# Static numbering of the shared statistics PSUM bank, and reworked waits for the squares, softmax denominators and head weights in the attention phase

A Trainium2 kernel in raw Bass for eight cores, reviewed for correctness before it was run.

## The reference

~~~python
import numpy as np
import jax
import jax.numpy as jnp
def _softmax(x, axis=-1):
    return jax.nn.softmax(x, axis=axis)
def _gelu(x):
    return jax.nn.gelu(x, approximate=True)
def _silu(x):
    return jax.nn.silu(x)
def _sigmoid(x):
    return jax.nn.sigmoid(x)
def _layernorm(x, axis=-1, eps=1e-5):
    m = jnp.mean(x, axis=axis, keepdims=True)
    v = jnp.var(x, axis=axis, keepdims=True)
    return (x - m) / jnp.sqrt(v + eps)
def _scatter_add(tgt, idx, src, axis=0):
    return tgt.at[idx].add(src)
def _segment_sum(src, seg, n):
    return jax.ops.segment_sum(src, seg, n)
kernel_name = 'mk_sandwich_d1_jaxref_2048_765626'
def setup_inputs(seed: int = 0):
    np.random.seed(seed)
    _w = jnp.asarray
    def _L0_attn_setup():
        import jax, jax.numpy as jnp
        import numpy as np
        D_MODEL = 2048
        N_HEADS = 16
        HEAD_DIM = D_MODEL // N_HEADS
        B, T = (2, 2048)
        key = jax.random.key(seed)
        ks = jax.random.split(key, 9)
        s = 0.02
        x = jax.random.normal(ks[0], (B, T, D_MODEL), dtype=jnp.float32)
        Wq = jax.random.normal(ks[1], (N_HEADS, D_MODEL, HEAD_DIM), dtype=jnp.float32) * s
        bq = jax.random.normal(ks[2], (N_HEADS, HEAD_DIM), dtype=jnp.float32) * s
        Wk = jax.random.normal(ks[3], (N_HEADS, D_MODEL, HEAD_DIM), dtype=jnp.float32) * s
        bk = jax.random.normal(ks[4], (N_HEADS, HEAD_DIM), dtype=jnp.float32) * s
        Wv = jax.random.normal(ks[5], (N_HEADS, D_MODEL, HEAD_DIM), dtype=jnp.float32) * s
        bv = jax.random.normal(ks[6], (N_HEADS, HEAD_DIM), dtype=jnp.float32) * s
        Wo = jax.random.normal(ks[7], (D_MODEL, D_MODEL), dtype=jnp.float32) * s
        bo = jax.random.normal(ks[8], (D_MODEL,), dtype=jnp.float32) * s
        return {'x': x, 'Wq': Wq, 'bq': bq, 'Wk': Wk, 'bk': bk, 'Wv': Wv, 'bv': bv, 'Wo': Wo, 'bo': bo}
    _L0_attn_in = _L0_attn_setup()
    def _L0_ffn_setup():
        import jax, jax.numpy as jnp
        import numpy as np
        EPS = 1e-07
        def per_token_quant_int8(x, eps=EPS):
            absmax = jnp.max(jnp.abs(x), axis=-1, keepdims=True)
            scale = jnp.maximum(absmax, eps) / 127.0
            q = jnp.clip(jnp.round(x / scale), -128, 127).astype(jnp.int8)
            return (q, scale)
        key = jax.random.key(seed)
        k1, k2, k3, k4 = jax.random.split(key, 4)
        B, S, IN, OUT = (4, 4096, 2048, 2048)
        x = jax.random.normal(k1, (B, S, IN), dtype=jnp.float32)
        weight = jax.random.randint(k2, (OUT, IN), -127, 128, dtype=jnp.int32).astype(jnp.int8)
        w_scale = jax.random.uniform(k3, (OUT, 1), dtype=jnp.float32) * 0.01 + 0.0001
        bias = jax.random.normal(k4, (OUT,), dtype=jnp.float32)
        return {'x': x, 'weight': weight, 'w_scale': w_scale, 'bias': bias}
    _L0_ffn_in = _L0_ffn_setup()
    _d = {
        "L0_attn_x": _L0_attn_in["x"],
        "L0_attn_Wq": _L0_attn_in["Wq"],
        "L0_attn_bq": _L0_attn_in["bq"],
        "L0_attn_Wk": _L0_attn_in["Wk"],
        "L0_attn_bk": _L0_attn_in["bk"],
        "L0_attn_Wv": _L0_attn_in["Wv"],
        "L0_attn_bv": _L0_attn_in["bv"],
        "L0_attn_Wo": _L0_attn_in["Wo"],
        "L0_attn_bo": _L0_attn_in["bo"],
        "L0_ffn_weight": _L0_ffn_in["weight"],
        "L0_ffn_w_scale": _L0_ffn_in["w_scale"],
        "L0_ffn_bias": _L0_ffn_in["bias"],
    }
    _x0 = _d["L0_attn_x"]
    _d["L0_attn_x"] = jax.random.normal(jax.random.fold_in(jax.random.key(seed), 1), (4, 4096, 2048), dtype=_x0.dtype)
    del _x0
    return _d
def reference(L0_attn_x, L0_attn_Wq, L0_attn_bq, L0_attn_Wk, L0_attn_bk, L0_attn_Wv, L0_attn_bv, L0_attn_Wo, L0_attn_bo, L0_ffn_weight, L0_ffn_w_scale, L0_ffn_bias):
    def _L0_attn_ref(x, Wq, bq, Wk, bk, Wv, bv, Wo, bo):
        import jax, jax.numpy as jnp
        import numpy as np
        D_MODEL = 2048
        N_HEADS = 16
        HEAD_DIM = D_MODEL // N_HEADS
        B, T = (2, 2048)
        Bn, Tn, C = x.shape
        H, _, D = Wq.shape
        scale = D ** (-0.5)
        q = jnp.einsum('btc,hcd->bhtd', x, Wq) + bq[None, :, None, :]
        k = jnp.einsum('btc,hcd->bhtd', x, Wk) + bk[None, :, None, :]
        v = jnp.einsum('btc,hcd->bhtd', x, Wv) + bv[None, :, None, :]
        scores = jnp.einsum('bhtd,bhsd->bhts', q, k) * scale
        neg = jnp.finfo(scores.dtype).min
        causal = jnp.triu(jnp.full((Tn, Tn), neg, dtype=scores.dtype), k=1)
        probs = jax.nn.softmax(scores + causal, axis=-1)
        y = jnp.einsum('bhts,bhsd->bhtd', probs, v)
        y = y.transpose(0, 2, 1, 3).reshape(Bn, Tn, H * D)
        return y @ Wo + bo
    def _L0_ffn_ref(x, weight, w_scale, bias):
        import jax, jax.numpy as jnp
        import numpy as np
        EPS = 1e-07
        def per_token_quant_int8(x, eps=EPS):
            absmax = jnp.max(jnp.abs(x), axis=-1, keepdims=True)
            scale = jnp.maximum(absmax, eps) / 127.0
            q = jnp.clip(jnp.round(x / scale), -128, 127).astype(jnp.int8)
            return (q, scale)
        q, in_scale = per_token_quant_int8(x)
        acc = jnp.einsum('bsk,nk->bsn', q, weight, preferred_element_type=jnp.int32)
        out = acc.astype(jnp.float32) * in_scale * w_scale[:, 0] + bias
        return out.astype(jnp.float16)
    x = L0_attn_x
    x = x + _layernorm(_L0_attn_ref(_layernorm(x, axis=-1), L0_attn_Wq, L0_attn_bq, L0_attn_Wk, L0_attn_bk, L0_attn_Wv, L0_attn_bv, L0_attn_Wo, L0_attn_bo), axis=-1)
    x = x + _layernorm(_L0_ffn_ref(_layernorm(x, axis=-1), L0_ffn_weight, L0_ffn_w_scale, L0_ffn_bias), axis=-1)
    return x
~~~

## The kernel before

This version failed with a data race:

~~~text
RaceCondition: Single-core race (core 0)
WRITE(sqk_88) without proper synchronization with prior op READ(sqk_88) which is PE instruction #1650, but this WRITE is only synchronized with PE instructions through #1633.
Prior Instruction I-3159 :  PE Matmult out=[dt.float32@ps_set+2560:[[4096, 32], [1, 512]]] in=[dt.bfloat16@sqk_88_set:[[2048, 128], [1, 512]], dt.bfloat16@ones_47_set:[[128, 128], [1, 32]]] start_tensor_calc=True stop_tensor_calc=True tile_size=(128, 32) tile_position=(0, 0) 
Current Instruction I-21547 : DVE TensorTensor out=[dt.bfloat16@sqk_88_set:[[2048, 128], [1, 512]]] in=[dt.bfloat16@kT0_83_set:[[4096, 128], [1, 512]], dt.bfloat16@kT0_83_set:[[4096, 128], [1, 512]]] op=AluOpType.mult  update:S[sq_ok]++1
~~~

Parts that the change does not touch are left out, as marked.

~~~python
import contextlib
import numpy as np
import ml_dtypes
import concourse.bass as bass
import concourse.mybir as mybir
from concourse.bass_utils import run_bass_kernel_spmd
F32 = mybir.dt.float32
BF16 = mybir.dt.bfloat16
I8 = mybir.dt.int8
ALU = mybir.AluOpType
AF = mybir.ActivationFunctionType
AX = mybir.AxisListType
LN_EPS = 1e-5
Q_EPS = 1e-7
ROUND = 12582912.0
T, C, H, D = 4096, 2048, 16, 128
NK = T // 128
NQ = NK // 2
KC = C // 128
NG = 4
SCALE = float(D) ** -0.5
NKCH = NK // 4
NQCH = NQ // 4
LAG = 3
RP = 12
JOBS = [("q", 0)] + [("k", c) for c in (7, 6, 5, 4, 0, 1, 2, 3)] + [("q", 1), ("q", 2), ("q", 3)]
NJ = len(JOBS)
JOB_OF = {job: j for j, job in enumerate(JOBS)}
LAST_K = JOB_OF[("k", 3)]
def key_list(c):
    full = [(s, 0, None) for s in range(4 * c)] + [(NQ + s, 0, None) for s in range(4 * c)]
    diag = []
    for i in range(4):
        diag.append((4 * c + i, i, "tri"))
        diag.append((NQ + 4 * c + i, i, "oth"))
    return full + diag
KEYS = [key_list(c) for c in range(NQCH)]
FIRST = [0]
for _c in range(NQCH):
    FIRST.append(FIRST[-1] + len(KEYS[_c]))
N = FIRST[NQCH]
GROUPS = [2] + [4] * (NQCH - 1)
def chunk_of(i):
    c = max(k for k in range(NQCH) if FIRST[k] <= i)
    return c, i - FIRST[c]
MASKS = [0]
for _i in range(N):
    _c, _v = chunk_of(_i)
    MASKS.append(MASKS[-1] + (KEYS[_c][_v][2] is not None))
NM = MASKS[N]
NB = N // 4
def filler(i):
    return min(16 * NJ, (16 * NJ * i + N - 3) // (N - 2))
def done_step(j):
    return next(i for i in range(N) if filler(i + 1) >= 16 * j + 16)
def bound_kind(j):
    kind, c = JOBS[j]
    if kind == "q":
        return ("q", c)
    before = [x for x in JOBS[:j + 1] if x[0] == "k"]
    return ("k", len(before) // 4 - 1) if len(before) % 4 == 0 else None
DONE = [done_step(j) for j in range(NJ)]
BOUND_AT = {DONE[j] + 3: j for j in range(NJ) if bound_kind(j)}
COMB_AT = [FIRST[c + 1] - 1 + LAG + 4 for c in range(NQCH)]
def bound_due(g):
    for h in (g // N + 1, g // N):
        i = g - (h - 1) * N
        if 1 <= h < H and i in BOUND_AT:
            return h, BOUND_AT[i]
    return None
def comb_due(g, late=0):
    g -= late
    for h in (g // N, g // N - 1):
        i = g - h * N
        if 0 <= h < H and i in COMB_AT:
            return h, COMB_AT.index(i)
    return None
J_KQ0 = 2 * NK
J_V2 = J_KQ0 + NJ
J_B = J_V2 + 2 * NK
def kq_job(h, j):
    return J_KQ0 + j if h == 0 else J_B + (h - 1) * NJ + j
def v_seq(g, t):
    return 2 * t + g if g < 2 else g * NK + t
SEMS = (["const_in", "cst", "wqk0", "wqk1"]
        + ["wv%d%d" % (s, k) for s in range(2) for k in range(4)]
        + ["x_in%d" % i for i in range(3)]
        + ["bn_a", "ve_a", "sd_a", "rs_a", "nm_a", "ln_a", "tp_mm", "tp_ev"]
        + ["job_mm", "job_ev"] + ["vs%d" % i for i in range(4)] + ["vl0", "vl1"]
        + ["sq_ok", "misc_mm", "misc_rd", "kr_ok", "km_ok", "qm_ok", "bt_ok", "pw_ok", "negb_ok"]
        + ["s_mm", "exp_ok", "mask_ok", "pv_mm", "den_mm", "hi_ok", "lo_ok", "rec_ok", "y_ev"]
        + ["ys%d" % i for i in range(4)]
        + ["wo%d" % i for i in range(4)] + ["w8%d" % i for i in range(4)]
        + ["cc_in", "bo_in", "bo_a", "bo_ok", "yj0", "yj1", "xc0", "xc1", "xc2"]
        + ["o_mm", "bn_c", "mv_c", "ve_c", "sd_c", "rs_c", "nm_c", "ln2", "x1_ok", "ln3",
           "am_ok", "sc_ok", "rc_ok", "qt_ok", "qn_ok", "qx0", "qx1", "f_mm", "f_ev", "fb_ok",
           "ln4", "res_ok", "out0", "out1", "out2"])
class Seen:
    def __init__(self, eng, sems):
        self.eng, self.sems, self.top = eng, sems, {}
    def wait_ge(self, name, value):
        if value > self.top.get(name, 0):
            self.top[name] = value
            self.eng.wait_ge(self.sems[name], value)
def build_nc():
# ... lines 106 to 108 left out
    def dram(name, shape, dtype, kind=None):
        return (nc.dram_tensor(name, shape, dtype, kind=kind) if kind else
                nc.dram_tensor(name, shape, dtype)).ap()
# ... lines 112 to 126 left out
    with contextlib.ExitStack() as top:
        S = {k: top.enter_context(nc.semaphore(k)) for k in SEMS}
        base = 8448
        area = base + 2 * KC * T
        KB = 1024
        def at(name, shape, dtype, off):
            return nc.alloc_sbuf_tensor_at(name, shape, dtype, offset=off)
        xT = at("xT", [128, KC * T], BF16, base)
        small = area
# ... lines 136 to 151 left out
        km = at("km", [128, 2], F32, small + 2016)
        qm = at("qm", [128, NQCH], F32, small + 2048)
        bt = at("bt", [128, 1], F32, small + 2080)
        pw = at("pw", [128, 1], F32, small + 2112)
        half = at("half", [128, 1], F32, small + 2144)
        negb = at("negb", [128, 2 * NQCH], F32, small + 2176)
        d_am = at("d_am", [128, 1], F32, small + 2208)
        r127 = at("r127", [128, 1], F32, small + 2240)
# ... lines 160 to 164 left out
        A = area + 3 * KB
# ... lines 166 to 169 left out
        bvb = at("bvb", [128, C], F32, A + 68 * KB)
        wqk = [at("wqk0", [128, 2, KC, 128], BF16, A + 76 * KB),
               at("wqk1", [128, 2, KC, 128], BF16, A + 68 * KB)]
        v_sb = [at("v_sb%d" % p, [128, NK, 128], BF16, A + 8 * KB * p) for p in range(2)]
        kT = [at("kT0", [128, T], BF16, A + 32 * KB), at("kT1", [128, T], BF16, A + 16 * KB)]
        qT = [at("qT0", [128, NQ * 128], BF16, A + 40 * KB),
# ... lines 176 to 179 left out
        P = at("P", [128, RP, 512], BF16, A + 49 * KB)
        hi = at("hi", [128, 512], BF16, A + 61 * KB)
        lo = at("lo", [128, 512], BF16, A + 62 * KB)
        rb = at("rb", [128, 512], F32, A + 64 * KB)
        x1 = [at("x1_0", [128, C], F32, A), at("x1_1", [128, C], F32, A + 8 * KB),
              at("x1_2", [128, C], F32, A + 16 * KB)]
# ... lines 186 to 195 left out
        with nc.psum_tensor("tp", [128, 4, 1024], BF16) as tp:
            pass
        ps = top.enter_context(nc.psum_tensor("ps", [128, 8, 512], F32))
        S_BANK, Y_BANK, DEN, MISC, JOB = 0, 2, 4, 5, 6
# ... lines 200 to 212 left out
        def sync_program(sp):
# ... lines 214 to 218 left out
            def load_x(t):
                if t >= 3:
                    w.wait_ge("ln_a", t - 2)
                sp.dma_start(out=xin[:, t % 3, :], in_=x_seq[t * 128:(t + 1) * 128, :]
                             ).then_inc(S["x_in%d" % (t % 3)], 16)
            def store_v(g, t, job):
                n = v_seq(g, t)
                w.wait_ge("job_ev", job + 1)
                sp.dma_start(out=v_g[g, t * 128:(t + 1) * 128, :], in_=vst[:, n % 4, :]
                             ).then_inc(S["vs%d" % (n % 4)], 16)
            load_x(0)
            load_x(1)
            sp.dma_start(out=bvb[:, :], in_=bv_b).then_inc(S["const_in"], 16)
            load_x(2)
            for t in range(NK):
                if t + 3 < NK:
                    load_x(t + 3)
                for g in range(2):
                    store_v(g, t, 2 * t + g)
            for g in range(2, 4):
                for t in range(NK):
                    store_v(g, t, J_V2 + (g - 2) * NK + t)
                if g == 2:
                    load_v(sp, w, 0)
                    load_v(sp, w, 1)
            for h in range(H):
                if h >= 1 and h + 1 < H:
                    load_v(sp, w, h + 1)
                if h == H - 1:
                    w.wait_ge("job_mm", J_B + (H - 1) * NJ)
                    sp.dma_start(out=wsc[:, :], in_=wsc_b).then_inc(S["cc_in"], 16)
                    sp.dma_start(out=fb[:, :], in_=fbias_b).then_inc(S["cc_in"], 16)
                    w.wait_ge("pv_mm", (H - 1) * N)
                    sp.dma_start(out=bof[0:1, :], in_=bo_row).then_inc(S["bo_in"], 16)
                    sp.dma_start(out=bof[32:33, :], in_=bo_row).then_inc(S["bo_in"], 16)
                for c in range(NQCH):
                    n = h * NQCH + c
                    w.wait_ge("y_ev", n + 1)
                    sp.dma_start(
# ... lines 258 to 275 left out
            load_y(1)
            w.wait_ge("y_ev", H * NQCH)
            load_xc(0)
            load_xc(1)
# ... lines 280 to 293 left out
            for i in range(3):
                w.wait_ge("out%d" % i, 16 * len(range(i, NQ, 3)))
        def load_v(sp, w, h):
            g, p = h // 4, h % 2
            for i in range(4):
                last = max(v_seq(min(g, 1), NK - 1) if g < 2 else v_seq(g, NK - 1), 0)
                w.wait_ge("vs%d" % i, 16 * len([n for n in range(last + 1) if n % 4 == i]))
            if h < 2:
                w.wait_ge("job_mm", J_V2 + NK)
            else:
                w.wait_ge("pv_mm", (h - 1) * N)
            sp.dma_start(out=v_sb[p][:, :, :],
# ... lines 306 to 311 left out
        def gpsimd_program(g):
# ... lines 313 to 318 left out
            def load_wqk(h):
                p = 0 if h == 0 else (h - 1) % 2
                if h == 1:
                    w.wait_ge("job_mm", J_V2)
                if h == 2:
                    w.wait_ge("job_ev", J_B)
                    for i in range(4):
                        w.wait_ge("vs%d" % i, 16 * NK)
                if h >= 3:
                    w.wait_ge("job_mm", J_B + (h - 2) * NJ)
                g.dma_start(out=wqk[p][:, 0, :, :], in_=wq_p[h, :, :]).then_inc(S["wqk%d" % p], 16)
                g.dma_start(out=wqk[p][:, 1, :, :], in_=wk_p[h, :, :]).then_inc(S["wqk%d" % p], 16)
            def bound(h, c):
                n = h * NQCH + c
                w.wait_ge("qm_ok", n + 1)
                w.wait_ge("km_ok", 4 * (h + 1))
                if n >= 1:
                    w.wait_ge("pw_ok", n)
                g.tensor_tensor(bt[:, :], qm[:, c:c + 1], km[:, h % 2:h % 2 + 1], ALU.mult
                                ).then_inc(S["bt_ok"], 1)
                w.wait_ge("bt_ok", n + 1)
                if n >= 1:
                    w.wait_ge("negb_ok", n)
                g.tensor_tensor(pw[:, :], bt[:, :], half[:, :], ALU.pow).then_inc(S["pw_ok"], 1)
                w.wait_ge("pw_ok", n + 1)
                if h >= 2:
                    w.wait_ge("exp_ok", (h - 1) * N)
                s = (h % 2) * NQCH + c
                g.tensor_scalar(negb[:, s:s + 1], pw[:, :], -SCALE, None, ALU.mult
                                ).then_inc(S["negb_ok"], 1)
            for k in range(4):
                load_wv(0, k)
# ... lines 351 to 357 left out
            w.wait_ge("cst", 1)
            for c in range(NQCH):
                bound(0, c)
            load_wqk(1)
            for h in range(H):
                if h + 2 < H:
                    load_wqk(h + 2)
                if h + 1 == H - 1:
                    for n in range(4):
                        w.wait_ge("job_mm", kq_job(H - 1, JOB_OF[("k", 7 - n)]) + 1)
                        o = (7 - n) * KC * 512
                        for k in range(4):
# ... lines 370 to 372 left out
                if h + 1 < H:
                    for c in range(NQCH):
                        bound(h + 1, c)
            w.wait_ge("job_mm", J_B + (H - 1) * NJ)
            for n in range(4):
                o = (3 - n) * KC * 512
                g.dma_start(out=xT[:, o:o + KC * 512], in_=w8_p[n, :, :]
                            ).then_inc(S["w8%d" % n], 16)
            w.wait_ge("cc_in", 32)
            for j in range(NQ):
                w.wait_ge("f_ev", 4 * j + 4)
                g.tensor_tensor(fo[:, :], fo[:, :], fb[:, :], ALU.add).then_inc(S["fb_ok"], 1)
        def tensor_program(pe):
            w = Seen(pe, S)
            misc = [0]
            def transposes(t):
                w.wait_ge("ln_a", t + 1)
                for u in (2 * t, 2 * t + 1):
                    if u >= 4:
                        w.wait_ge("tp_ev", u - 3)
                    for k in range(8):
                        kc = (u % 2) * 8 + k
                        mm = pe.transpose(tp[:, u % 4, k * 128:(k + 1) * 128],
                                          xln[:, t % 2, kc * 128:(kc + 1) * 128], ident[:, :])
                    mm.then_inc(S["tp_mm"], 1)
            def open_job(job):
                if job >= 2:
                    w.wait_ge("job_ev", job - 1)
                return JOB + job % 2
            def v_job(grp, t, job):
                b = open_job(job)
                w.wait_ge("tp_ev", 2 * t + 2)
                for kc in range(KC):
                    w.wait_ge("wv%d%d" % (grp % 2, kc // 4), 16 * (grp // 2 + 1))
                    mm = pe.matmul(ps[:, b, :], xt_cols(t, 1, kc), wv[grp % 2][:, kc, :],
                                   start=(kc == 0), stop=(kc == KC - 1))
                mm.then_inc(S["job_mm"], 1)
            def kq_matmul(h, m):
                j, kc = m // 16, m % 16
                kind, c = JOBS[j]
                p = 0 if h == 0 else (h - 1) % 2
                job = kq_job(h, j)
                if kc == 0:
                    open_job(job)
                    w.wait_ge("wqk%d" % p, 32 * (h // 2 + 1 if p == 0 else h // 2))
                if kind == "q":
                    mm = pe.matmul(ps[:, JOB + job % 2, :], wqk[p][:, 0, kc, :],
                                   xt_cols(4 * c, 4, kc), start=(kc == 0), stop=(kc == 15))
                else:
                    mm = pe.matmul(ps[:, JOB + job % 2, :], wqk[p][:, 1, kc, :],
                                   xt_cols(4 * c, 4, kc), start=(kc == 0), stop=(kc == 15))
                if kc == 15:
                    mm.then_inc(S["job_mm"], 1)
            def open_misc():
                if misc[0] >= 1:
                    w.wait_ge("misc_rd", misc[0])
                misc[0] += 1
            def bound_sums(h, j):
                kind, i = bound_kind(j)
                w.wait_ge("sq_ok", h * NJ + j + 1)
                open_misc()
                if kind == "q":
                    mm = pe.matmul(ps[:, MISC, :], ones[:, :], sqq[:, :], start=True, stop=True)
                else:
                    for q in range(4):
                        mm = pe.matmul(ps[32 * q:32 * q + 32, MISC, :], ones[:, 0:32],
                                       sqk[:, q, :], start=True, stop=True)
                mm.then_inc(S["misc_mm"], 1)
            def scores(s):
                h, i = s // N, s % N
                c, v = chunk_of(i)
                kt, q0, _ = KEYS[c][v]
                p = h % 2
                if v == 0:
                    w.wait_ge("job_ev", kq_job(h, max(JOB_OF[("q", c)], LAST_K)) + 1)
                if s >= 2:
                    w.wait_ge("exp_ok", s - 1)
                pe.matmul(ps[:, S_BANK + s % 2, q0 * 128:512], kT[p][:, kt * 128:(kt + 1) * 128],
                          qT[p][:, c * 512 + q0 * 128:(c + 1) * 512], start=True, stop=True
                          ).then_inc(S["s_mm"], 1)
            def values(s):
                h, i = s // N, s % N
                c, v = chunk_of(i)
                kt, q0, mask = KEYS[c][v]
                n = h * NQCH + c
                if mask:
                    w.wait_ge("mask_ok", h * NM + MASKS[i + 1])
                else:
                    w.wait_ge("exp_ok", s + 1)
                if v == 0:
                    w.wait_ge("vl%d" % (h % 2), 16 * (h // 2 + 1))
                    if n >= 2:
                        w.wait_ge("y_ev", n - 1)
                pe.matmul(ps[:, Y_BANK + n % 2, q0 * 128:512], v_sb[h % 2][:, kt, :],
                          P[:, s % RP, q0 * 128:512], start=(v == 0),
                          stop=(v == len(KEYS[c]) - 1)).then_inc(S["pv_mm"], 1)
            def sums(s):
                h, i = s // N, s % N
                c, v = chunk_of(i)
                n, gr = h * NQCH + c, GROUPS[c]
                if v == 3 and n >= 1:
                    w.wait_ge("lo_ok", n)
                for u in range(v - 3, v + 1):
                    q0, q = KEYS[c][u][1], u % gr
                    mm = pe.matmul(ps[32 * q:32 * q + 32, DEN, q0 * 128:512], ones[:, 0:32],
                                   P[:, (s - v + u) % RP, q0 * 128:512],
                                   start=(u < gr), stop=(u >= len(KEYS[c]) - gr))
                mm.then_inc(S["den_mm"], 1)
            def combine(h, c):
                sel = sel2 if GROUPS[c] == 2 else sel4
                w.wait_ge("lo_ok", h * NQCH + c + 1)
                open_misc()
                pe.matmul(ps[:, MISC, :], sel[:, :], hi[:, :], start=True, stop=False)
                pe.matmul(ps[:, MISC, :], sel[:, :], lo[:, :], start=False, stop=True
                          ).then_inc(S["misc_mm"], 1)
            w.wait_ge("const_in", 80)
            transposes(0)
            for t in range(NK):
                if t + 1 < NK:
                    transposes(t + 1)
                for grp in range(2):
                    v_job(grp, t, 2 * t + grp)
            w.wait_ge("cst", 1)
            for j in range(NJ):
                for kc in range(KC):
                    kq_matmul(0, 16 * j + kc)
                if j >= 2 and bound_kind(j - 2):
                    bound_sums(0, j - 2)
            for grp in range(2, 4):
                for t in range(NK):
                    v_job(grp, t, J_V2 + (grp - 2) * NK + t)
                    if grp == 2 and t < 2 and bound_kind(NJ - 2 + t):
                        bound_sums(0, NJ - 2 + t)
            for s in range(H * N + LAG + 5):
                h, i = s // N, s % N
                if s < H * N:
                    scores(s)
                    if h + 1 < H:
                        for m in range(filler(i), filler(i + 1)):
                            kq_matmul(h + 1, m)
                if comb_due(s):
                    combine(*comb_due(s))
                if bound_due(s):
                    bound_sums(*bound_due(s))
                u = s - LAG
                if 0 <= u < H * N:
                    values(u)
# ... lines 520 to 522 left out
            used = 0
            for kind, j in c_order:
                if kind == "o":
                    w.wait_ge("yj%d" % (j % 2), 16 * (j // 2 + 1))
                    b = 4 if j == 1 else 0
                    if j == 2:
                        w.wait_ge("ln2", 1)
                    if j >= 3:
                        w.wait_ge("ln2", j)
                    if j == 0:
                        w.wait_ge("y_ev", H * NQCH)
                    for n in range(4):
                        w.wait_ge("wo%d" % n, 64)
                        pe.matmul(ps[:, b + n, :], sel2[:, :], bohl[:, n * 512:(n + 1) * 512],
                                  start=True, stop=False)
                        for hc in range(H):
                            mm = pe.matmul(ps[:, b + n, :], yj[:, j % 2, hc, :], wo_cols(n, hc),
                                           start=False, stop=(hc == H - 1))
                        mm.then_inc(S["o_mm"], 1)
                else:
                    w.wait_ge("qx%d" % (j % 2), 16 * (j // 2 + 1))
                    if j == 0:
                        w.wait_ge("ln2", 2)
                    for n in range(4):
# ... lines 547 to 549 left out
                        for kc in range(KC):
                            mm = pe.matmul(ps[:, 4 + n, :], qx[:, j % 2, kc, :], w8_cols(n, kc),
                                           start=(kc == 0), stop=(kc == KC - 1))
                        mm.then_inc(S["f_mm"], 1)
        def scalar_program(a):
            w = Seen(a, S)
            for t in range(NK):
                w.wait_ge("ve_a", t + 1)
                if t >= 1:
# ... lines 559 to 574 left out
            for s in range(H * N):
# ... lines 576 to 578 left out
                if v == 0:
                    w.wait_ge("negb_ok", h * NQCH + c + 1)
                w.wait_ge("s_mm", s + 1)
                if s >= RP:
                    w.wait_ge("pv_mm", s - RP + 1)
                    w.wait_ge("den_mm", (s - RP) // 4 + 1)
                k = (h % 2) * NQCH + c
                a.activation(P[:, s % RP, q0 * 128:512], ps[:, S_BANK + s % 2, q0 * 128:512],
                             AF.Exp, bias=negb[:, k:k + 1], scale=SCALE).then_inc(S["exp_ok"], 1)
            def deviation(i):
# ... lines 589 to 603 left out
            for j in range(NQ + 1):
# ... lines 605 to 609 left out
                if j < NQ:
                    b = 4 if j == 1 else 0
                    deviation(i)
                    w.wait_ge("nm_c", i + 1)
                    if j >= 1:
                        w.wait_ge("qn_ok", j)
                    a.activation(wrk[:, :], ps[:, b:b + 4, :].rearrange("p a b -> p (a b)"),
                                 AF.Identity, bias=c_nm[:, i % 4:i % 4 + 1],
                                 scale=c_rs[:, i % 4:i % 4 + 1]).then_inc(S["ln2"], 1)
                    i += 1
                    deviation(i)
                    w.wait_ge("nm_c", i + 1)
                    w.wait_ge("x1_ok", j + 1)
                    a.activation(wrk[:, :], x1[j % 3][:, :], AF.Identity,
                                 bias=c_nm[:, i % 4:i % 4 + 1],
                                 scale=c_rs[:, i % 4:i % 4 + 1]).then_inc(S["ln3"], 1)
                    i += 1
            last_norm(NQ - 1, i)
        def vector_program(v):
            w = Seen(v, S)
            misc = [0]
            v.memset(ones[:, :], 1.0)
            v.memset(sel2[:, :], 0.0)
            v.memset(sel4[:, :], 0.0)
            v.memset(half[:, :], 0.5)
            v.memset(rnd[:, :], ROUND)
            v.memset(c127[:, :], 127.0).then_inc(S["bo_a"], 1)
            w.wait_ge("bo_a", 1)
            v.reciprocal(r127[:, :], c127[:, :]).then_inc(S["bo_a"], 1)
            w.wait_ge("bo_a", 2)
            for q in range(4):
                if q < 2:
                    v.memset(sel2[32 * q:32 * q + 1, :], 1.0)
                last = v.memset(sel4[32 * q:32 * q + 1, :], 1.0)
            last.then_inc(S["cst"], 1)
            def norm_of(src, i, tag, waits=None):
# ... lines 646 to 658 left out
                b = i % 4
                v.reciprocal(c_rs[:, b:b + 1], c_sd[:, :]).then_inc(S["rs_" + tag], 1)
                w.wait_ge("rs_" + tag, i + 1)
                v.tensor_scalar(c_nm[:, b:b + 1], mv[:, 0:1], c_rs[:, b:b + 1], -1.0,
                                ALU.mult, ALU.mult).then_inc(S["nm_" + tag], 1)
            def x_stats(t):
# ... lines 665 to 668 left out
                    w.wait_ge("ln_a", t - 3)
                norm_of(xin[:, t % 3, :], t, "a")
            def v_out(grp, t, job):
                n = v_seq(grp, t)
                w.wait_ge("job_mm", job + 1)
                if n >= 4:
                    w.wait_ge("vs%d" % (n % 4), 16 * (n // 4))
                v.tensor_tensor(vst[:, n % 4, :], ps[:, JOB + job % 2, :],
                                bvb[:, grp * 512:(grp + 1) * 512], ALU.add
                                ).then_inc(S["job_ev"], 1)
            def kq_out(h, j):
                kind, c = JOBS[j]
                job, p, n = kq_job(h, j), h % 2, h * NJ + j
                w.wait_ge("job_mm", job + 1)
                if h >= 2 and j == 0:
                    w.wait_ge("s_mm", (h - 1) * N)
                if kind == "q":
                    dst, src = qT[p][:, c * 512:(c + 1) * 512], sqq[:, :]
                    v.tensor_scalar(dst, ps[:, JOB + job % 2, :], bqk[:, h:h + 1], None,
                                    ALU.add).then_inc(S["job_ev"], 1)
                else:
                    k = [x for x in JOBS[:j] if x[0] == "k"]
                    dst, src = kT[p][:, c * 512:(c + 1) * 512], sqk[:, len(k) % 4, :]
                    v.tensor_scalar(dst, ps[:, JOB + job % 2, :], bqk[:, H + h:H + h + 1], None,
                                    ALU.add).then_inc(S["job_ev"], 1)
                w.wait_ge("job_ev", job + 1)
                if misc[0] >= 1:
                    w.wait_ge("misc_mm", misc[0])
                v.tensor_tensor(src, dst, dst, ALU.mult).then_inc(S["sq_ok"], 1)
            def bound_max(h, j):
                kind, i = bound_kind(j)
                misc[0] += 1
                w.wait_ge("misc_mm", misc[0])
                if kind == "q":
                    n = h * NQCH + i
                    if n >= NQCH:
                        w.wait_ge("bt_ok", n - NQCH + 1)
                    v.tensor_reduce(qm[:, i:i + 1], ps[:, MISC, :], AX.X, ALU.max)
                    v.engine_nop().then_inc(S["qm_ok"], 1)
                    v.engine_nop().then_inc(S["misc_rd"], 1)
                    return
                v.tensor_reduce(kr[:, i:i + 1], ps[:, MISC, :], AX.X, ALU.max
                                ).then_inc(S["misc_rd"], 1)
                if i == 0:
                    return
                w.wait_ge("misc_rd", misc[0])
                v.tensor_tensor(km1[:, :], kr[:, 0:1], kr[:, 1:2], ALU.max).then_inc(S["kr_ok"], 1)
                w.wait_ge("kr_ok", 3 * h + 1)
                for q in range(4):
                    last = v.tensor_copy(kq[0:32, q:q + 1], km1[32 * q:32 * q + 32, :])
                last.then_inc(S["kr_ok"], 1)
                w.wait_ge("kr_ok", 3 * h + 2)
                v.tensor_reduce(kq[32:64, 0:1], kq[0:32, :], AX.X, ALU.max).then_inc(S["kr_ok"], 1)
                w.wait_ge("kr_ok", 3 * h + 3)
                if h >= 2:
                    w.wait_ge("bt_ok", (h - 1) * NQCH)
                for q in range(4):
                    v.tensor_copy(km[32 * q:32 * q + 32, h % 2:h % 2 + 1], kq[32:64, 0:1]
                                  ).then_inc(S["km_ok"], 1)
            def mask(s):
                h, i = s // N, s % N
                c, u = chunk_of(i)
                _, q0, kind = KEYS[c][u]
                if not kind:
                    return
                m = tri if kind == "tri" else oth
                w.wait_ge("exp_ok", s + 1)
                blk = P[:, s % RP, q0 * 128:q0 * 128 + 128]
                v.tensor_tensor(blk, blk, m[:, :], ALU.mult).then_inc(S["mask_ok"], 1)
            def split_sums(h, c):
                n, r = h * NQCH + c, 32 * GROUPS[c]
                w.wait_ge("den_mm", (h * N + FIRST[c + 1]) // 4)
                if n >= 1:
                    w.wait_ge("rec_ok", 2 * n)
                v.tensor_copy(hi[0:r, :], ps[0:r, DEN, :]).then_inc(S["hi_ok"], 1)
                w.wait_ge("hi_ok", n + 1)
                v.tensor_tensor(lo[0:r, :], ps[0:r, DEN, :], hi[0:r, :], ALU.subtract
                                ).then_inc(S["lo_ok"], 1)
            def invert(h, c, part):
                n = h * NQCH + c
                o = part * 256
                if part == 0:
                    misc[0] += 1
                    w.wait_ge("misc_mm", misc[0])
                    if n >= 1:
                        w.wait_ge("y_ev", n)
                v.reciprocal(rb[:, o:o + 256], ps[:, MISC, o:o + 256]).then_inc(S["rec_ok"], 1)
                if part == 0:
                    return
                v.engine_nop().then_inc(S["misc_rd"], 1)
                w.wait_ge("rec_ok", 2 * n + 2)
                w.wait_ge("pv_mm", h * N + FIRST[c + 1])
                if n >= 4:
                    w.wait_ge("ys%d" % (n % 4), 16 * (n // 4))
                v.tensor_tensor(yT[:, n % 4, :], ps[:, Y_BANK + n % 2, :], rb[:, :], ALU.mult
                                ).then_inc(S["y_ev"], 1)
            def split_bias():
                w.wait_ge("bo_in", 32)
                w.wait_ge("sq_ok", H * NJ)
                w.wait_ge("s_mm", (H - 1) * N)
                w.wait_ge("misc_mm", misc[0])
                v.memset(bohl[:, :], 0.0).then_inc(S["bo_a"], 1)
                v.tensor_copy(bhi[32:33, :], bof[32:33, :]).then_inc(S["bo_a"], 1)
                w.wait_ge("bo_a", 4)
                v.tensor_copy(bohl[0:1, :], bof[0:1, :])
                v.tensor_tensor(bohl[32:33, :], bof[32:33, :], bhi[32:33, :], ALU.subtract
                                ).then_inc(S["bo_ok"], 1)
            w.wait_ge("const_in", 80)
            for t in range(3):
                x_stats(t)
            for t in range(NK):
                v_out(0, t, 2 * t)
                if t + 3 < NK:
                    x_stats(t + 3)
                v_out(1, t, 2 * t + 1)
            w.wait_ge("ln_a", NK)
            w.wait_ge("tp_mm", 2 * NK)
            v.memset(hi[:, :], 0.0)
            v.memset(lo[:, :], 0.0)
            for j in range(NJ):
                kq_out(0, j)
                if j >= 2 and bound_kind(j - 2):
                    bound_max(0, j - 2)
            for grp in range(2, 4):
                for t in range(NK):
                    v_out(grp, t, J_V2 + (grp - 2) * NK + t)
                    if grp == 2 and t < 2 and bound_kind(NJ - 2 + t):
                        bound_max(0, NJ - 2 + t)
            for s in range(H * N + LAG + 8):
                if 1 <= s <= H * N:
                    mask(s - 1)
                h, i = (s - 1) // N, (s - 1) % N
                if s >= 1 and h + 1 < H and i in DONE:
                    for j in [k for k in range(NJ) if DONE[k] == i]:
                        kq_out(h + 1, j)
                if comb_due(s, 1):
                    invert(*comb_due(s, 1), 0)
                if comb_due(s, 2):
                    invert(*comb_due(s, 2), 1)
                if bound_due(s - 1):
                    bound_max(*bound_due(s - 1))
                if comb_due(s, -3):
                    split_sums(*comb_due(s, -3))
                if s == (H - 1) * N + 40:
                    split_bias()
            def quant_scale(j):
                w.wait_ge("ln3", j + 1)
                v.tensor_reduce(d_am[:, :], wrk[:, :], AX.X, ALU.max, apply_absolute_value=True
                                ).then_inc(S["am_ok"], 1)
                w.wait_ge("am_ok", j + 1)
                v.tensor_scalar(insc[:, j:j + 1], d_am[:, :], Q_EPS, r127[:, :], ALU.max,
                                ALU.mult).then_inc(S["sc_ok"], 1)
                w.wait_ge("sc_ok", j + 1)
                v.reciprocal(d_rc[:, j % 2:j % 2 + 1], insc[:, j:j + 1]).then_inc(S["rc_ok"], 1)
            def quant_out(j):
                w.wait_ge("qt_ok", j + 1)
# ... lines 825 to 828 left out
            def f_out(j, n):
                w.wait_ge("f_mm", 4 * j + n + 1)
                if j >= 1 and n == 0:
                    w.wait_ge("res_ok", j)
                v.scalar_tensor_tensor(fo[:, n * 512:(n + 1) * 512], ps[:, 4 + n, :],
                                       insc[:, j:j + 1], wsc[:, n * 512:(n + 1) * 512],
                                       ALU.mult, ALU.mult).then_inc(S["f_ev"], 1)
            def finish(j, i):
# ... lines 837 to 840 left out
                v.tensor_tensor(x1[j % 3][:, :], fo[:, :], x1[j % 3][:, :], ALU.add
                                ).then_inc(S["res_ok"], 1)
            w.wait_ge("y_ev", H * NQCH)
            w.wait_ge("cc_in", 32)
            w.wait_ge("exp_ok", H * N)
# ... lines 846 to 848 left out
            for j in range(NQ + 1):
# ... lines 850 to 854 left out
                if j < NQ:
                    b = 4 if j == 1 else 0
                    if i >= 1:
                        w.wait_ge("nm_c", i)
                    norm_of(ps[:, b:b + 4, :].rearrange("p a b -> p (a b)"), i, "c",
                            ("o_mm", 4 * j + 1))
                    i += 1
# ... lines 862 to 881 left out
        with nc.Block() as blk:
# ... lines 883 to 886 left out
            blk.vector(vector_program)
    return nc
def make_in_maps(x, Wq, bq, Wk, bk, Wv, bv, Wo, bo, w8, w_scale, fbias):
    bf = ml_dtypes.bfloat16
    B = x.shape[0]
    def per_head(w):
        return np.ascontiguousarray(
            w.reshape(H, KC, 128, D).transpose(0, 2, 1, 3).reshape(H, 128, C))
    def per_group(w):
# ... lines 896 to 930 left out
_NC_CACHE = {}
def kernel(L0_attn_x, L0_attn_Wq, L0_attn_bq, L0_attn_Wk, L0_attn_bk,
# ... lines 933 to 935 left out
    B = x.shape[0]
# ... lines 937 to 949 left out
~~~

## The change

The change replaces the running counters for the shared MISC bank with one precomputed order, `MISC_AT`, which the tensor, vector and GpSimd programs all use for `misc_mm` and `misc_rd`. Each write of `sqq` or `sqk` waits for the exact bound matmul that last read that buffer. Each rewrite of `hi`/`lo` waits for the previous combine, and completion is signalled by the reading instruction itself instead of a trailing nop. The `wqk0` load count is corrected for odd heads, and the vector engine waits for all V stores before it enters the attention loop.

~~~diff
--- before.py
+++ after.py
@@ -81,14 +81,22 @@
 def kq_job(h, j):
     return J_KQ0 + j if h == 0 else J_B + (h - 1) * NJ + j
 def v_seq(g, t):
     return 2 * t + g if g < 2 else g * NK + t
+def misc_order():
+    uses = [("bound", 0, j) for j in range(NJ) if bound_kind(j)]
+    for g in range(H * N + LAG + 5):
+        due = [("comb",) + x for x in [comb_due(g)] if x] + [("bound",) + x for x in [bound_due(g)] if x]
+        assert len(due) < 2
+        uses += due
+    return {use: n for n, use in enumerate(uses)}
+MISC_AT = misc_order()
 SEMS = (["const_in", "cst", "wqk0", "wqk1"]
         + ["wv%d%d" % (s, k) for s in range(2) for k in range(4)]
         + ["x_in%d" % i for i in range(3)]
         + ["bn_a", "ve_a", "sd_a", "rs_a", "nm_a", "ln_a", "tp_mm", "tp_ev"]
         + ["job_mm", "job_ev"] + ["vs%d" % i for i in range(4)] + ["vl0", "vl1"]
-        + ["sq_ok", "misc_mm", "misc_rd", "kr_ok", "km_ok", "qm_ok", "bt_ok", "pw_ok", "negb_ok"]
+        + ["sq_ok", "misc_mm", "misc_rd", "kr_ok", "km_ok", "bt_ok", "pw_ok", "negb_ok"]
         + ["s_mm", "exp_ok", "mask_ok", "pv_mm", "den_mm", "hi_ok", "lo_ok", "rec_ok", "y_ev"]
         + ["ys%d" % i for i in range(4)]
         + ["wo%d" % i for i in range(4)] + ["w8%d" % i for i in range(4)]
         + ["cc_in", "bo_in", "bo_a", "bo_ok", "yj0", "yj1", "xc0", "xc1", "xc2"]
@@ -329,9 +337,9 @@
                 g.dma_start(out=wqk[p][:, 0, :, :], in_=wq_p[h, :, :]).then_inc(S["wqk%d" % p], 16)
                 g.dma_start(out=wqk[p][:, 1, :, :], in_=wk_p[h, :, :]).then_inc(S["wqk%d" % p], 16)
             def bound(h, c):
                 n = h * NQCH + c
-                w.wait_ge("qm_ok", n + 1)
+                w.wait_ge("misc_rd", MISC_AT[("bound", h, JOB_OF[("q", c)])] + 1)
                 w.wait_ge("km_ok", 4 * (h + 1))
                 if n >= 1:
                     w.wait_ge("pw_ok", n)
                 g.tensor_tensor(bt[:, :], qm[:, c:c + 1], km[:, h % 2:h % 2 + 1], ALU.mult
@@ -383,9 +391,8 @@
                 w.wait_ge("f_ev", 4 * j + 4)
                 g.tensor_tensor(fo[:, :], fo[:, :], fb[:, :], ALU.add).then_inc(S["fb_ok"], 1)
         def tensor_program(pe):
             w = Seen(pe, S)
-            misc = [0]
             def transposes(t):
                 w.wait_ge("ln_a", t + 1)
                 for u in (2 * t, 2 * t + 1):
                     if u >= 4:
@@ -413,25 +420,24 @@
                 p = 0 if h == 0 else (h - 1) % 2
                 job = kq_job(h, j)
                 if kc == 0:
                     open_job(job)
-                    w.wait_ge("wqk%d" % p, 32 * (h // 2 + 1 if p == 0 else h // 2))
+                    w.wait_ge("wqk%d" % p, 32 * ((h + 1) // 2 + 1 if p == 0 else h // 2))
                 if kind == "q":
                     mm = pe.matmul(ps[:, JOB + job % 2, :], wqk[p][:, 0, kc, :],
                                    xt_cols(4 * c, 4, kc), start=(kc == 0), stop=(kc == 15))
                 else:
                     mm = pe.matmul(ps[:, JOB + job % 2, :], wqk[p][:, 1, kc, :],
                                    xt_cols(4 * c, 4, kc), start=(kc == 0), stop=(kc == 15))
                 if kc == 15:
                     mm.then_inc(S["job_mm"], 1)
-            def open_misc():
-                if misc[0] >= 1:
-                    w.wait_ge("misc_rd", misc[0])
-                misc[0] += 1
+            def open_misc(*use):
+                if MISC_AT[use] >= 1:
+                    w.wait_ge("misc_rd", MISC_AT[use])
             def bound_sums(h, j):
                 kind, i = bound_kind(j)
                 w.wait_ge("sq_ok", h * NJ + j + 1)
-                open_misc()
+                open_misc("bound", h, j)
                 if kind == "q":
                     mm = pe.matmul(ps[:, MISC, :], ones[:, :], sqq[:, :], start=True, stop=True)
                 else:
                     for q in range(4):
@@ -480,9 +486,9 @@
                 mm.then_inc(S["den_mm"], 1)
             def combine(h, c):
                 sel = sel2 if GROUPS[c] == 2 else sel4
                 w.wait_ge("lo_ok", h * NQCH + c + 1)
-                open_misc()
+                open_misc("comb", h, c)
                 pe.matmul(ps[:, MISC, :], sel[:, :], hi[:, :], start=True, stop=False)
                 pe.matmul(ps[:, MISC, :], sel[:, :], lo[:, :], start=False, stop=True
                           ).then_inc(S["misc_mm"], 1)
             w.wait_ge("const_in", 80)
@@ -626,9 +632,8 @@
                     i += 1
             last_norm(NQ - 1, i)
         def vector_program(v):
             w = Seen(v, S)
-            misc = [0]
             v.memset(ones[:, :], 1.0)
             v.memset(sel2[:, :], 0.0)
             v.memset(sel4[:, :], 0.0)
             v.memset(half[:, :], 0.5)
@@ -677,9 +682,9 @@
                                 bvb[:, grp * 512:(grp + 1) * 512], ALU.add
                                 ).then_inc(S["job_ev"], 1)
             def kq_out(h, j):
                 kind, c = JOBS[j]
-                job, p, n = kq_job(h, j), h % 2, h * NJ + j
+                job, p = kq_job(h, j), h % 2
                 w.wait_ge("job_mm", job + 1)
                 if h >= 2 and j == 0:
                     w.wait_ge("s_mm", (h - 1) * N)
                 if kind == "q":
@@ -691,28 +696,30 @@
                     dst, src = kT[p][:, c * 512:(c + 1) * 512], sqk[:, len(k) % 4, :]
                     v.tensor_scalar(dst, ps[:, JOB + job % 2, :], bqk[:, H + h:H + h + 1], None,
                                     ALU.add).then_inc(S["job_ev"], 1)
                 w.wait_ge("job_ev", job + 1)
-                if misc[0] >= 1:
-                    w.wait_ge("misc_mm", misc[0])
+                before = [(g, i) for g in (h - 1, h) for i in range(NJ)
+                          if g >= 0 and bound_kind(i) and JOBS[i][0] == kind
+                          and (g, i) < (h, j)]
+                if before:
+                    w.wait_ge("misc_mm", MISC_AT[("bound",) + before[-1]] + 1)
                 v.tensor_tensor(src, dst, dst, ALU.mult).then_inc(S["sq_ok"], 1)
             def bound_max(h, j):
                 kind, i = bound_kind(j)
-                misc[0] += 1
-                w.wait_ge("misc_mm", misc[0])
+                use = MISC_AT[("bound", h, j)]
+                w.wait_ge("misc_mm", use + 1)
                 if kind == "q":
                     n = h * NQCH + i
                     if n >= NQCH:
                         w.wait_ge("bt_ok", n - NQCH + 1)
-                    v.tensor_reduce(qm[:, i:i + 1], ps[:, MISC, :], AX.X, ALU.max)
-                    v.engine_nop().then_inc(S["qm_ok"], 1)
-                    v.engine_nop().then_inc(S["misc_rd"], 1)
+                    v.tensor_reduce(qm[:, i:i + 1], ps[:, MISC, :], AX.X, ALU.max
+                                    ).then_inc(S["misc_rd"], 1)
                     return
                 v.tensor_reduce(kr[:, i:i + 1], ps[:, MISC, :], AX.X, ALU.max
                                 ).then_inc(S["misc_rd"], 1)
                 if i == 0:
                     return
-                w.wait_ge("misc_rd", misc[0])
+                w.wait_ge("misc_rd", use + 1)
                 v.tensor_tensor(km1[:, :], kr[:, 0:1], kr[:, 1:2], ALU.max).then_inc(S["kr_ok"], 1)
                 w.wait_ge("kr_ok", 3 * h + 1)
                 for q in range(4):
                     last = v.tensor_copy(kq[0:32, q:q + 1], km1[32 * q:32 * q + 32, :])
@@ -738,26 +745,25 @@
             def split_sums(h, c):
                 n, r = h * NQCH + c, 32 * GROUPS[c]
                 w.wait_ge("den_mm", (h * N + FIRST[c + 1]) // 4)
                 if n >= 1:
-                    w.wait_ge("rec_ok", 2 * n)
+                    w.wait_ge("misc_mm", MISC_AT[("comb", (n - 1) // NQCH, (n - 1) % NQCH)] + 1)
                 v.tensor_copy(hi[0:r, :], ps[0:r, DEN, :]).then_inc(S["hi_ok"], 1)
                 w.wait_ge("hi_ok", n + 1)
                 v.tensor_tensor(lo[0:r, :], ps[0:r, DEN, :], hi[0:r, :], ALU.subtract
                                 ).then_inc(S["lo_ok"], 1)
             def invert(h, c, part):
                 n = h * NQCH + c
-                o = part * 256
+                use = MISC_AT[("comb", h, c)]
                 if part == 0:
-                    misc[0] += 1
-                    w.wait_ge("misc_mm", misc[0])
+                    w.wait_ge("misc_mm", use + 1)
                     if n >= 1:
                         w.wait_ge("y_ev", n)
-                v.reciprocal(rb[:, o:o + 256], ps[:, MISC, o:o + 256]).then_inc(S["rec_ok"], 1)
-                if part == 0:
+                    v.reciprocal(rb[:, 0:256], ps[:, MISC, 0:256]).then_inc(S["rec_ok"], 1)
                     return
-                v.engine_nop().then_inc(S["misc_rd"], 1)
-                w.wait_ge("rec_ok", 2 * n + 2)
+                v.reciprocal(rb[:, 256:512], ps[:, MISC, 256:512]).then_inc(S["misc_rd"], 1)
+                w.wait_ge("rec_ok", n + 1)
+                w.wait_ge("misc_rd", use + 1)
                 w.wait_ge("pv_mm", h * N + FIRST[c + 1])
                 if n >= 4:
                     w.wait_ge("ys%d" % (n % 4), 16 * (n // 4))
                 v.tensor_tensor(yT[:, n % 4, :], ps[:, Y_BANK + n % 2, :], rb[:, :], ALU.mult
@@ -765,9 +771,9 @@
             def split_bias():
                 w.wait_ge("bo_in", 32)
                 w.wait_ge("sq_ok", H * NJ)
                 w.wait_ge("s_mm", (H - 1) * N)
-                w.wait_ge("misc_mm", misc[0])
+                w.wait_ge("misc_mm", MISC_AT[("bound", H - 1, JOB_OF[("q", 3)])] + 1)
                 v.memset(bohl[:, :], 0.0).then_inc(S["bo_a"], 1)
                 v.tensor_copy(bhi[32:33, :], bof[32:33, :]).then_inc(S["bo_a"], 1)
                 w.wait_ge("bo_a", 4)
                 v.tensor_copy(bohl[0:1, :], bof[0:1, :])
@@ -785,16 +791,18 @@
             w.wait_ge("tp_mm", 2 * NK)
             v.memset(hi[:, :], 0.0)
             v.memset(lo[:, :], 0.0)
             for j in range(NJ):
-                kq_out(0, j)
                 if j >= 2 and bound_kind(j - 2):
                     bound_max(0, j - 2)
+                kq_out(0, j)
             for grp in range(2, 4):
                 for t in range(NK):
                     v_out(grp, t, J_V2 + (grp - 2) * NK + t)
                     if grp == 2 and t < 2 and bound_kind(NJ - 2 + t):
                         bound_max(0, NJ - 2 + t)
+            for i in range(4):
+                w.wait_ge("vs%d" % i, 16 * NK)
             for s in range(H * N + LAG + 8):
                 if 1 <= s <= H * N:
                     mask(s - 1)
                 h, i = (s - 1) // N, (s - 1) % N
~~~

## The check

The check is the build for the chip, then a run in the instruction-level simulator with its race detector on. The run must end, and the outputs must be finite and agree with the reference within bounds. The ways it can end:

A. it passes
B. a data race: two accesses to the same memory (SBUF, PSUM or DRAM) that nothing orders, a PSUM bank conflict among them
C. a semaphore race: a wait that different increments can meet, or an increment or clear that is not ordered with a wait and can change what the wait sees
D. deadlock or hang: instructions wait on each other for ever, whether the build finds the cycle, the simulator stops, or the run times out
E. NaN or inf turns up in an output or on the way
F. wrong values: finite, but they differ from the reference by more than the check allows
G. a read of memory that was never written or still holds another tile's data, or an access out of bounds
H. the build refuses the kernel: no space, an operand or instruction that the hardware rules do not allow, or a check of the builder such as low-precision accumulation
I. the chip stops the program with an error

## The review, before the run

**Reported race.** Head 0's `sqk` slot 0 is rewritten by `kq_out(0,5)` and read by `bound_sums(0,4)`, which PE issues after `kq_matmul(0,6)`. The new `before[-1]` is (0,4), use 1, so DVE waits for `misc_mm` ≥ 2. That covers all four quadrant matmuls, because the increment sits on the last one. For keys, jobs 1–4 wait on (h-1,8) and jobs 5–8 on (h,4). Every q job waits on the q job before it. Both buffers are closed.

**Order of MISC.**
- `DONE` is 6,12,19,25,32,38,45,51,58,64,71,77, so bounds fall at steps 9,35,61,67,74,80 and combines at 14,30,54,86.
- Modulo 80 these are 9,35,61,67,74,0 and 14,30,54,6. None collide, so the assert holds.
- Head 0 takes indices 0–5, then (1,0)=6, comb(0,0)=7, and so on up to 160 uses.
- PE emits this order. DVE reads a bound one step later and finishes a combine two steps later, which keeps the order.
- There is one `misc_mm` and one `misc_rd` per use. `misc_rd` for a combine is on the second reciprocal, so both reads precede the release.

**Head 0 deadlock.** `kq_out(0,10)` waits for `bound_sums(0,9)`, which needs `misc_rd` ≥ 3. `bound_max(0,8)` now runs earlier in the same DVE iteration, so this is met. `kq_matmul(0,11)` needs only job 9 evacuated. `kq_out(0,11)` waits for `bound_sums(0,10)`, which follows `v_job(2,0)`; that job needs only job 10 evacuated. `job_ev` is raised before the square's wait, so no cycle forms.

**Main loop deadlock.** PE step s needs DVE's mask from step s-2 and `lo_ok` from step s-3. DVE step s needs PE step s-1 at most. The tightest MISC case is the bound at step 9, which needs `misc_rd` from DVE step 8, which in turn needs the combine at step 6. It is satisfiable.

**hi, lo, rb.** `split_sums` waits on the previous combine's `misc_mm`. `rec_ok` now rises once per chunk and is waited as `n + 1`. The second half of `rb` is covered by `misc_rd` ≥ `use + 1`. The Trainium skill (VectorE) says same-engine read-after-write needs a semaphore; both halves have one.

**qm, km, negb.** `misc_rd` is now attached to the reduce that writes `qm`. Reuse is held by `bt_ok` and `exp_ok`.

**wqk.** `wqk0` holds heads 0,1,3,5…; `(h + 1) // 2 + 1` gives 1,2,3,4. `wqk1` holds 2,4,…; `h // 2` gives 1,2. Reloads from head 3 on wait for head h-2's `job_mm`, and head 1's waits for head 0's.

**vst against rb.** There are 128 stores over four semaphores, so 32 × 16 = 512 = `16 * NK`. The sync program issues them without needing DVE's main loop.

**PSUM.** S, Y, DEN and JOB banks are held by `exp_ok`, `y_ev`, `lo_ok` and `job_ev`. DEN opens one group per 32-partition quadrant, which the Trainium skill (PSUM) treats as independent zero regions.

**Numerics.** The Cauchy bound puts exponents near -13, safe in fp32 and bf16. The split denominator keeps precision. For c=0, hi/lo rows beyond 64 meet zeros in `sel2` and were zeroed at the start.

**Least trust.** The earlier run stopped in head 0, so the second V pass, the attention loop and the whole output/FFN phase were not exercised by it. The SBUF aliases reused late (`bof`, `bohl`, the y prefetch before `w.wait_ge("y_ev", H * NQCH)`, `wrk`, `fo`) have parts that are not shown. A leftover `rec_ok` wait with the old count there would hang, but none is visible.

Chances: A 0.57, B 0.21, C 0.03, D 0.07, E 0.01, F 0.06, G 0.02, H 0.02, I 0.01.

Forecast: A

## The result

The version passed the check. It also gave the right result on a Trainium2 chip.

## Why

**The race in the earlier run is closed.** The counts identify the pair. Before head 0's projections PE issues 32 × (16 transposes + 32 V matmuls) = 1536 matmuls. Jobs 0 to 2 add 48 and `bound_sums(0, 0)` adds 1. Jobs 3 to 5 bring the total to 1633 and job 6 to 1649, so #1650 is the first matmul of `bound_sums(0, 4)`, reading `sqk` slot 0. The racing write is `kq_out(0, 5)`, which reuses slot 0. It was ordered only through #1633, the `job_mm` of its own job.

The old counter `misc[0]` was still 1 there, because `bound_max(0, 4)` came later on DVE. The new line `w.wait_ge("misc_mm", MISC_AT[("bound",) + before[-1]] + 1)` finds (0, 4), use 1, and waits for 2. The increment is on the last quadrant matmul, so all four reads are covered. Without the `+ 1` the wait would again be for 1, and the race would return.

**The stronger wait does not deadlock, because the head 0 loop was reordered.** `kq_out(0, 10)` now waits for `misc_mm` ≥ 4, which comes from `bound_sums(0, 9)`. PE issues that after job 11, and it needs `misc_rd` ≥ 3, given by `bound_max(0, 8)`. In DVE's j = 10 trip, `bound_max(0, 8)` now stands before `kq_out(0, 10)`. In the old order DVE would wait in `kq_out(0, 10)` for PE, and PE would wait for the `bound_max` behind it. That combination was not run.

`kq_out(0, 11)` is safe too. `bound_sums(0, 10)` stands after `v_job(2, 0)`, which needs job 10's `job_ev`, and it needs `bound_max(0, 9)`, which precedes `kq_out(0, 11)`.

**The static MISC order matches both engines.** Bounds fall at steps 9, 35, 61, 67, 74 and 80 of a head, combines at 14, 30, 54 and 86. Taken modulo 80 they are distinct, so `assert len(due) < 2` holds. DVE finishes a bound one step later and a combine two steps later. The smallest gap after a combine is three steps (6 to 9), so the consuming order equals the producing order. Each use raises `misc_mm` once and `misc_rd` once; for a combine the latter is on the second reciprocal.

**The denominators.** `hi` and `lo` are rewritten only after the previous combine's `misc_mm`, which is on the matmul that reads `lo`. `rec_ok` now rises once per chunk, and its wait became `n + 1`. Keeping `2 * n + 2` would make DVE wait at n = 0 for an increment that only DVE itself could give (not run). `misc_rd` ≥ `use + 1` covers the second half of `rb`.

**The head weights.** `wqk0` serves heads 0, 1, 3, 5 and so on. For head 1 the old expression gave 32, which head 0's load already met; the new one gives 64. Head 3 now waits for 96 instead of 64.

**GpSimd reads of `qm`.** The increment is now on the reduce that writes `qm`, and the wait names that use's number. The next write of the same column is held by `bt_ok`.

**What the evidence does not settle.** The earlier run stopped at its first race in head 0. It does not show which of the other edits were necessary, among them the `wqk0` count, the final wait on the V stores and the removal of the nops. The pass shows that the whole kernel holds together, including lines that are left out, but not how narrow the margins there are.

## On a chip

For this version a run on a Trainium2 chip also gave the right result, so nothing is open for that run. In general a simulator pass leaves real timing open: the Trainium skill's page on PSUM says two engines meeting in one bank and quadrant raise an error and can corrupt data, so orders must rest on semaphores, as the printed `misc_mm` and `misc_rd` waits do.

## The review in hindsight

The forecast was right. The deciding step was to recompute what each new wait asks for, "The new `before[-1]` is (0,4), use 1, so DVE waits for `misc_mm` ≥ 2", and then to test the stronger waits for a cycle under "Head 0 deadlock". Working out the bound and combine steps modulo 80, together with DVE's lag of one and two steps, showed that the one shared order is followed by both engines.

Two steps rest on less than they seem to. "vst against rb" takes an overlap for granted, though the placement of `vst` is in a part left out; only the wait's count of 512 and the sync program's independence of DVE's main loop could be checked. "Exponents near -13" is given without its working. Neither affected the outcome. The review also says of the reordered loop that `bound_max(0,8)` "now runs earlier in the same DVE iteration, so this is met", without drawing out that the old order would have locked with the new waits.

## What to carry to other kernels

When a wait is strengthened to close a race, find the instruction that gives the awaited increment and check that nothing it needs stands behind the new wait in the waiter's own program. When running counters on several engines are replaced by a precomputed order, compute the order once with real step numbers and check that producer and consumer both follow it, with one increment per use. If the number of increments per trip changes, recompute every wait on that semaphore. For a buffer that serves an irregular set of trips, tabulate the load count for the first few; a wait that an earlier load already meets does not guard the later load.
